# Rebalancing engine work around the phase boundaries: first-layer norm split, causal-mask matmuls, the expert-phase prologue and the closing normalisation

A Trainium2 kernel in raw Bass, reviewed for correctness before it was run.

## The reference

~~~python
import numpy as np
import jax
import jax.numpy as jnp
def _softmax(x, axis=-1):
    return jax.nn.softmax(x, axis=axis)
def _gelu(x):
    return jax.nn.gelu(x, approximate=True)
def _silu(x):
    return jax.nn.silu(x)
def _sigmoid(x):
    return jax.nn.sigmoid(x)
def _layernorm(x, axis=-1, eps=1e-05):
    m = jnp.mean(x, axis=axis, keepdims=True)
    v = jnp.var(x, axis=axis, keepdims=True)
    return (x - m) / jnp.sqrt(v + eps)
def _scatter_add(tgt, idx, src, axis=0):
    return tgt.at[idx].add(src)
def _segment_sum(src, seg, n):
    return jax.ops.segment_sum(src, seg, n)
kernel_name = 'mk_sandwich_d1_jaxref_r8_5f1181'
def setup_inputs(seed: int=0):
    np.random.seed(seed)
    _w = jnp.asarray
    def _L0_attn_setup():
        import jax, jax.numpy as jnp
        import numpy as np
        D_MODEL = 256
        N_HEADS = 16
        D_HEAD = D_MODEL // N_HEADS
        key = jax.random.key(seed)
        kx, kq, kk, kv, ko = jax.random.split(key, 5)
        s = 1.0 / np.sqrt(D_MODEL)
        return {'x': jax.random.normal(kx, (4, 256, D_MODEL), dtype=jnp.float32), 'Wq': jax.random.normal(kq, (D_MODEL, D_MODEL), dtype=jnp.float32) * s, 'Wk': jax.random.normal(kk, (D_MODEL, D_MODEL), dtype=jnp.float32) * s, 'Wv': jax.random.normal(kv, (D_MODEL, D_MODEL), dtype=jnp.float32) * s, 'Wo': jax.random.normal(ko, (D_MODEL, D_MODEL), dtype=jnp.float32) * s}
    _L0_attn_in = _L0_attn_setup()
    def _L0_ffn_setup():
        import jax, jax.numpy as jnp
        import numpy as np
        H = 256
        NH = 16
        NOPE = 128
        ROPE = 64
        VD = 128
        QHD = NOPE + ROPE
        E = 16
        I = 176
        TOPK = 4
        NSH = 2
        SHI = I * NSH
        EPS = 1e-06
        B, S = (2, 128)
        def rmsnorm(x, w):
            return x * jax.lax.rsqrt(jnp.mean(x * x, axis=-1, keepdims=True) + EPS) * w
        key = jax.random.key(seed)
        ks = jax.random.split(key, 12)
        sd = lambda fan_in: 1.0 / np.sqrt(fan_in)
        return {'hidden_states': jax.random.normal(ks[0], (B, S, H), jnp.float32), 'positions': jnp.broadcast_to(jnp.arange(S, dtype=jnp.int32), (B, S)), 'ln1_w': jnp.ones((H,), jnp.float32), 'ln2_w': jnp.ones((H,), jnp.float32), 'q_w': jax.random.normal(ks[1], (NH * QHD, H), jnp.float32) * sd(H), 'kv_w': jax.random.normal(ks[2], (NH * (NOPE + VD) + ROPE, H), jnp.float32) * sd(H), 'o_w': jax.random.normal(ks[3], (H, NH * VD), jnp.float32) * sd(NH * VD), 'gate_w': jax.random.normal(ks[4], (E, H), jnp.float32) * sd(H), 'w1': jax.random.normal(ks[5], (E, 2 * I, H), jnp.float32) * sd(H), 'w2': jax.random.normal(ks[6], (E, H, I), jnp.float32) * sd(I), 'sh_gu_w': jax.random.normal(ks[7], (2 * SHI, H), jnp.float32) * sd(H), 'sh_down_w': jax.random.normal(ks[8], (H, SHI), jnp.float32) * sd(SHI)}
    _L0_ffn_in = _L0_ffn_setup()
    _d = {'L0_attn_x': _L0_attn_in['x'], 'L0_attn_Wq': _L0_attn_in['Wq'], 'L0_attn_Wk': _L0_attn_in['Wk'], 'L0_attn_Wv': _L0_attn_in['Wv'], 'L0_attn_Wo': _L0_attn_in['Wo'], 'L0_ffn_positions': _L0_ffn_in['positions'], 'L0_ffn_ln1_w': _L0_ffn_in['ln1_w'], 'L0_ffn_ln2_w': _L0_ffn_in['ln2_w'], 'L0_ffn_q_w': _L0_ffn_in['q_w'], 'L0_ffn_kv_w': _L0_ffn_in['kv_w'], 'L0_ffn_o_w': _L0_ffn_in['o_w'], 'L0_ffn_gate_w': _L0_ffn_in['gate_w'], 'L0_ffn_w1': _L0_ffn_in['w1'], 'L0_ffn_w2': _L0_ffn_in['w2'], 'L0_ffn_sh_gu_w': _L0_ffn_in['sh_gu_w'], 'L0_ffn_sh_down_w': _L0_ffn_in['sh_down_w']}
    _x0 = _d['L0_attn_x']
    _d['L0_attn_x'] = jax.random.normal(jax.random.fold_in(jax.random.key(seed), 1), (4, 512, 256), dtype=_x0.dtype)
    del _x0
    return _d
def reference(L0_attn_x, L0_attn_Wq, L0_attn_Wk, L0_attn_Wv, L0_attn_Wo, L0_ffn_positions, L0_ffn_ln1_w, L0_ffn_ln2_w, L0_ffn_q_w, L0_ffn_kv_w, L0_ffn_o_w, L0_ffn_gate_w, L0_ffn_w1, L0_ffn_w2, L0_ffn_sh_gu_w, L0_ffn_sh_down_w):
    def _L0_attn_ref(x, Wq, Wk, Wv, Wo):
        import jax, jax.numpy as jnp
        import numpy as np
        D_MODEL = 256
        N_HEADS = 16
        D_HEAD = D_MODEL // N_HEADS
        B, S, _ = x.shape
        scale = D_HEAD ** (-0.5)
        def split_heads(t):
            return t.reshape(B, S, N_HEADS, D_HEAD).transpose(0, 2, 1, 3)
        q = split_heads(x @ Wq.T)
        k = split_heads(x @ Wk.T)
        v = split_heads(x @ Wv.T)
        sim = jnp.einsum('bhsd,bhtd->bhst', q, k) * scale
        causal = jnp.tril(jnp.ones((S, S), dtype=bool))
        sim = jnp.where(causal[None, None], sim, -jnp.inf)
        weights = jax.nn.softmax(sim, axis=-1)
        out = jnp.einsum('bhst,bhtd->bhsd', weights, v)
        out = out.transpose(0, 2, 1, 3).reshape(B, S, D_MODEL)
        return out @ Wo.T
    def _L0_ffn_ref(hidden_states, positions, ln1_w, ln2_w, q_w, kv_w, o_w, gate_w, w1, w2, sh_gu_w, sh_down_w):
        import jax, jax.numpy as jnp
        import numpy as np
        H = 256
        NH = 16
        NOPE = 128
        ROPE = 64
        VD = 128
        QHD = NOPE + ROPE
        E = 16
        I = 176
        TOPK = 4
        NSH = 2
        SHI = I * NSH
        EPS = 1e-06
        B, S = (2, 128)
        def rmsnorm(x, w):
            return x * jax.lax.rsqrt(jnp.mean(x * x, axis=-1, keepdims=True) + EPS) * w
        b, s, h = hidden_states.shape
        x = rmsnorm(hidden_states, ln1_w)
        q = jnp.einsum('bsh,dh->bsd', x, q_w).reshape(b, s, NH, QHD)[..., :NOPE]
        kv = jnp.einsum('bsh,dh->bsd', x, kv_w)
        k = kv[..., :NH * NOPE].reshape(b, s, NH, NOPE)
        v = kv[..., NH * NOPE:NH * (NOPE + VD)].reshape(b, s, NH, VD)
        scale = QHD ** (-0.5)
        scores = jnp.einsum('bqnd,bknd->bnqk', q, k) * scale
        causal = jnp.tril(jnp.ones((s, s), bool))
        scores = jnp.where(causal, scores, -1000000000.0)
        p = jax.nn.softmax(scores, axis=-1)
        attn = jnp.einsum('bnqk,bknd->bqnd', p, v).reshape(b, s, NH * VD)
        attn_out = jnp.einsum('bsd,hd->bsh', attn, o_w)
        hid = hidden_states + attn_out
        x2 = rmsnorm(hid, ln2_w).reshape(-1, h)
        logits = x2 @ gate_w.T
        probs = jax.nn.softmax(logits, axis=-1)
        top_w, top_i = jax.lax.top_k(probs, TOPK)
        top_w = top_w / jnp.sum(top_w, axis=-1, keepdims=True)
        wfull = jnp.sum(jax.nn.one_hot(top_i, E, dtype=x2.dtype) * top_w[..., None], axis=1)
        gu = jnp.einsum('th,eih->tei', x2, w1)
        g, u = (gu[..., :I], gu[..., I:])
        act = jax.nn.silu(g) * u
        down = jnp.einsum('tei,ehi->teh', act, w2)
        routed = jnp.einsum('te,teh->th', wfull, down)
        sgu = x2 @ sh_gu_w.T
        sg, su = (sgu[..., :SHI], sgu[..., SHI:])
        shared = jax.nn.silu(sg) * su @ sh_down_w.T
        return hid + (routed + shared).reshape(b, s, h)
    x = L0_attn_x
    x = x + _layernorm(_L0_attn_ref(_layernorm(x, axis=-1), L0_attn_Wq, L0_attn_Wk, L0_attn_Wv, L0_attn_Wo), axis=-1)
    x = x + _layernorm(_L0_ffn_ref(_layernorm(x, axis=-1), L0_ffn_positions, L0_ffn_ln1_w, L0_ffn_ln2_w, L0_ffn_q_w, L0_ffn_kv_w, L0_ffn_o_w, L0_ffn_gate_w, L0_ffn_w1, L0_ffn_w2, L0_ffn_sh_gu_w, L0_ffn_sh_down_w), axis=-1)
    return x
_drawn_inputs = setup_inputs
def setup_inputs(seed=0):
    import zlib
    import numpy as np
    out = dict(_drawn_inputs(seed))
    spreads = {'L0_ffn_ln1_w': (1.0, 0.2), 'L0_ffn_ln2_w': (1.0, 0.2)}
    factors = {}
    for name, (base, spread) in spreads.items():
        noise = np.random.default_rng([zlib.crc32(name.encode()), seed]).standard_normal(out[name].shape)
        drawn = base * np.exp(spread * noise) if base else spread * noise
        out[name] = jnp.asarray(drawn.astype(out[name].dtype))
    for name, factor in factors.items():
        out[name] = (out[name] * factor).astype(out[name].dtype)
    return out
~~~

## The kernel before

This version passed the check below.

Parts that the change does not touch are left out, as marked.

~~~python
from contextlib import ExitStack
import concourse.bass as bass
from concourse import mybir
F32 = mybir.dt.float32
F32R = mybir.dt.float32r
BF16 = mybir.dt.bfloat16
ALU = mybir.AluOpType
ACT = mybir.ActivationFunctionType
AX = mybir.AxisListType
ds = bass.ds
P = 128
HI, LO = 0, 1
PARTS = ((HI, HI), (LO, HI), (HI, LO))
MASKED = -1e30
LN_EPS = 1e-5
RMS_EPS = 1e-6
def run_steps(eng, step, total, period, first, ahead):
    loops = (total - first - ahead) // period
    for k in range(first):
        step(0, k)
    with eng.Fori(0, loops) as it:
        for k in range(first, first + period):
# ... lines 23 to 25 left out
def sandwich_kernel(nc, x_d, qkv1_d, wo1_d, qkvo2_d, ln_w_d, gate_d, moe_d, stack_d, out_d):
    B, TB, D = x_d.shape
    C = D // P
    T = B * TB // P
    TPB = TB // P
    H1, H2 = 16, 2 * qkvo2_d.shape[0]
    DH1 = D // H1
    GH = P // DH1
    G1 = B * H1 // GH
    E = gate_d.shape[2]
    EI = 176
    MG, _, MGC, _ = moe_d.shape
    TOPK = 4
# ... lines 39 to 41 left out
    QOFF = [0]
    for kj in range(TPB):
        QOFF.append(QOFF[-1] + TB - P * kj)
    POFF = [P * qi * (qi + 1) // 2 for qi in range(TPB + 1)]
    CAUSAL = QOFF[TPB]
    ctx = ExitStack()
    with ctx:
        def sb(stack, name, shape, dt=F32):
            return stack.enter_context(nc.sbuf_tensor(name, shape, dt))
        def sem(name):
            return ctx.enter_context(nc.semaphore(name))
        bank = [ctx.enter_context(nc.psum_tensor(f"bank{i}", [P, 512], F32)) for i in range(8)]
# ... lines 54 to 150 left out
        PT1_BANK, STK_BANK, O1_BANK = (3, 4), (5, 6), 7
        def s1(t):
            return bank[S1_BANK[t]][:, S1_COL[t]:S1_COL[t] + P * (TPB - t)]
        def s2(t):
# ... lines 155 to 170 left out
        NE = MG * PER3
        SHC = 2 * EI // P
        SHU = SHC * B
# ... lines 174 to 185 left out
        def _(sp):
# ... lines 187 to 208 left out
            with sp.Fori(1, MG) as g:
                sp.wait_ge(e_split, g * MGC)
                sp.dma_start(raw_moe[:, :, :], moe_d[ds(g, 1)].rearrange("a p c n -> p (a c) n"))\
                    .then_inc(e_raw, 16)
# ... lines 213 to 221 left out
        def _(pool):
            pool.memset(ident[:, :], 0.0).then_inc(const, 1)
            pool.memset(mask_f[:, :], 0.0).then_inc(const, 1)
            pool.wait_ge(const, 2)
# ... lines 226 to 229 left out
            pool.wait_ge(const, 4)
            pool.tensor_copy(ident_b[:, :], ident[:, :]).then_inc(const, 1)
            pool.tensor_copy(mask_b[:, :], mask_f[:, :]).then_inc(const, 1)
            for i, cols in enumerate((slice(0, 2 * D), slice(2 * D, 3 * D))):
                pool.wait_ge(ph1_wh, i + 1)
                pool.tensor_tensor(qkv1_hl[:, LO, :, cols], qkv1[:, :, cols], f32(qkv1_hl[:, HI, :, cols]),
                                   ALU.subtract).then_inc(ph1_wl, 1)
            meet(pool, 0)
            pool.memset(v1_pad[:, :, :, :], 0.0).then_inc(a1_zero, 1)
# ... lines 239 to 244 left out
            def split2(raw, hi, lo, count, done):
                pool.tensor_copy(hi, raw).then_inc(b_half, 1)
                pool_wait(pool, b_half, count)
                pool.tensor_tensor(lo, raw, f32(hi), ALU.subtract).then_inc(done, 1)
            def split_qk(head, count):
                split2(*(w[:, 0:4 * C * P].rearrange("p (i h n) -> p i h n", i=2, h=2)[:, :, head, :]
# ... lines 251 to 263 left out
                if isinstance(n, int) and n >= N1:
                    return
                if not isinstance(n, int) or (n >= 2 and n + GH - 2 < N1):
                    pool_wait(pool, a1_pv, (n - 1) * TPB)
                    fill_v(it + (k + GH - 2) // GH, (k - 2) % GH)
            run_steps(pool, step1, N1, GH, 2, GH - 2)
            meet(pool, 1)
            pool.wait_ge(m_y, T // 2)
            pool.memset(acc[:, :, :], 0.0).then_inc(b_acc0, 1)
            for b in (1, 3):
                pool.wait_ge(m_u, TPB * (b + 1))
                tiles = slice(TPB * b, TPB * (b + 1))
                pool.tensor_tensor(x_sb[:, tiles, :], x_sb[:, tiles, :], mid_sb[:, tiles, :], ALU.add)\
                    .then_inc(m_x1, 1)
            pool.wait_ge(m_rms, 1)
            for i in range(T):
                pool.tensor_scalar(hs[:, i, :], x_sb[:, i, :], sm[:, 0, i:i + 1], sm[:, 1, i:i + 1],
                                   ALU.subtract, ALU.mult).then_inc(m_hs, 1)
            def step2(it, k):
                n = it * PER2 + k
# ... lines 284 to 303 left out
            pool.memset(f32(wT[:, :]), 0.0).then_inc(r_zero, 1)
            def split_moe(c, count):
                pool_wait(pool, e_half, count)
                pool.tensor_tensor(moe_hl[:, c, LO, :], raw_moe[:, c, :], f32(moe_hl[:, c, HI, :]),
                                   ALU.subtract).then_inc(e_split, 1)
            def take_rows(g, c):
                pool.tensor_copy(sel_c[:, c, :], sel_f[:, g, c, :]).then_inc(e_sel, 1)
            def all_rows(g0, g1):
                pool.memset(sel_f[:, g0:g1, :, :], 1.0).then_inc(r_sel, 1)
            def bound_rows(g0, g1, half, first_edge, count):
                pool.wait_ge(r_sel, count)
                part = sel_f[32 * half:32 * half + 32, g0:g1, :, :].rearrange("p g c n -> p (g c n)")
                skipped = g0 * MGC * P
                base, sign = (skipped, 1) if first_edge else (EI - 1 - skipped, -1)
                pool.affine_select(out=part, in_=part, compare_op=ALU.is_ge, fill=0.0, base=base,
                                   pattern=[[sign, (g1 - g0) * MGC * P]], channel_multiplier=-sign * EI)\
                    .then_inc(r_sel, 1)
            pool_wait(pool, e_raw, 16)
            for c in range(SHC):
                split_moe(c, c + 1)
            pool.wait_ge(r_tp, T // 2)
            pool.memset(acc[:, :, :], 0.0).then_inc(r_zero, 1)
            all_rows(0, 1)
            for i in range(4):
                bound_rows(0, 1, i // 2, i % 2 == 0, i + 1)
            pool.wait_ge(r_sel, 5)
            for c in range(SHC, MGC):
                take_rows(0, c)
                split_moe(c, c + 1)
            def step3(it, k):
                n = it * PER3 + k
                static = isinstance(n, int)
                if not static or n < NE:
                    pool_wait(pool, e_hh, n + 1)
                    pool.tensor_tensor(h_hl[:, k % 2, LO, :], h_t[:, k % 2, :], f32(h_hl[:, k % 2, HI, :]),
                                       ALU.subtract).then_inc(e_hlo, 1)
                if static and n == 0:
                    all_rows(1, MG)
                if static and 1 <= n <= 4:
                    pool.wait_ge(e_hlo, n + 1)
                    bound_rows(1, MG, (n - 1) // 2, n % 2 == 1, n + 5)
                    pool.wait_ge(r_sel, n + 6)
                m = k - 2
                if m >= 0 and place(m)[0] == B - 1 and (not static or it + m // PER3 + 1 < MG):
                    c = place(m)[1]
                    pool_wait(pool, e_raw, it * 16 + 16 * (m // PER3 + 2))
                    pool_wait(pool, e_dn, (n - 1) * C)
                    take_rows(it + (m // PER3 + 1), c)
                    split_moe(c, it * MGC + (MGC * (m // PER3 + 1) + c + 1))
            run_steps(pool, step3, NE + 2, PER3, PER3 + 2, 4)
            for b in range(B - 1):
                pool.wait_ge(f_u, TPB * (b + 1))
                tiles = slice(TPB * b, TPB * (b + 1))
                pool.tensor_tensor(u_out[:, tiles, :], u_out[:, tiles, :], x_sb[:, tiles, :], ALU.add)\
                    .then_inc(f_out, 1)
        @block.scalar
        def _(act):
            roots = [0]
            def take_root(cols=slice(0, T)):
                roots[0] += 1
                act.wait_ge(root_in, roots[0])
                act.activation(sm[:, 5, cols], sm[:, 3, cols], ACT.Sqrt).then_inc(root, 1)
            def take_xT1(b):
                for c in range(C):
                    act.wait_ge(ph1_tp, b * C + (c + 1))
                    if b >= 2:
                        act.wait_ge(ph1_mm, (b - 1) * 6)
                    act.activation(xT1[:, b % 2, HI, c, :], bank[c][:, :], ACT.Copy).then_inc(ph1_xT, 1)
            take_root(slice(0, TPB))
            act.wait_ge(w1_in, 16)
            for cols in (slice(0, 2 * D), slice(2 * D, 3 * D)):
                act.activation(qkv1_hl[:, HI, :, cols], qkv1[:, :, cols], ACT.Copy).then_inc(ph1_wh, 1)
            take_xT1(0)
            take_root(slice(TPB, T))
            for b in range(B):
                for m in range(4):
                    dst, scale = (q1_hl, SCALE1) if m < 2 else (k1_hl, 1.0)
                    act.wait_ge(ph1_mm, b * 6 + (m + 1))
                    act.activation(dst[:, b * 2 + m % 2, HI, :], bank[2 + m][:, :], ACT.Copy, scale=scale)\
                       .then_inc(ph1_hi, 1)
                if b == 0:
                    act.wait_ge(sel_in, 16)
                    act.activation(sel[:, :], sel_raw[:, :], ACT.Copy).then_inc(sel_ok, 1)
                if b + 1 < B:
                    take_xT1(b + 1)
                else:
                    act.wait_ge(gate_in, 16)
                    act.activation(gate_hl[:, :, HI, :], gate_raw[:, :, :], ACT.Copy).then_inc(gate_ok, 1)
                for i in range(2):
                    act.wait_ge(ph1_mm, b * 6 + (5 + i))
# ... lines 394 to 399 left out
            def take_stack(m_par, count):
                for w in range(2):
                    act.wait_ge(a1_sel, count + w + 1)
                    act.activation(stk[:, m_par, w, :], bank[STK_BANK[w]][:, :], ACT.Copy).then_inc(a1_stk, 1)
            def step1(it, k):
                n = it * GH + k
# ... lines 406 to 431 left out
                if softmax:
                    exp(2)
                    exp(3)
                if k % 2 == 0 and (not static or n // 2 + 1 < N1 // 2):
                    if not static or n >= 2:
                        act.wait_ge(a1_s, n * TPB)
                    take_stack((k // 2 + 1) % 2, n + 2)
            run_steps(act, step1, N1 + 1, GH, 2, 5)
            meet(act, 1)
            take_root()
            act.wait_ge(m_nrm, 1)
            for i in range(T):
                act.activation(mid_sb[:, i, :], bank[i // 2][:, D * (i % 2):D * (i % 2 + 1)], ACT.Identity,
                               bias=sm[:, 7, i:i + 1], scale=sm[:, 1, i:i + 1]).then_inc(m_u, 1)
            take_root()
            take_root()
            act.wait_ge(small_in, 16)
            act.wait_ge(m_rms, 1)
            def norm_half(b):
                for i in (TPB * b + 2, TPB * b + 3):
                    act.activation(mid_sb[:, i, :], x_sb[:, i, :], ACT.Identity, bias=sm[:, 7, i:i + 1],
                                   scale=sm[:, 9, i:i + 1]).then_inc(m_xna, 1)
            def take_xT(b):
                for c in range(C):
                    act.wait_ge(m_tp, b * C + c + 1)
                    act.activation(xT[:, HI, c, TB * b:TB * (b + 1)], bank[(b * C + c) % 4][:, :], ACT.Copy,
                                   scale=ln_w[:, 0, c:c + 1]).then_inc(m_hi, 1)
            for b in range(B):
# ... lines 460 to 463 left out
            def step2(it, k):
# ... lines 465 to 477 left out
                if prev:
                    for t in range(TPB):
# ... lines 480 to 483 left out
                        act.activation(pT2[:, HI, QOFF[kj]:QOFF[kj + 1]], bank[t][:, 0:TB - P * kj],
                                       ACT.Copy).then_inc(b_pth, 1)
                if here:
                    for t in range(TPB):
# ... lines 488 to 495 left out
                    for t in range(TPB):
                        qi = TPB - 1 - t
                        pt = p2[:, k % 2, POFF[qi]:POFF[qi + 1]]
                        act.activation(pt, pt, ACT.Copy, scale=stat2[:, 2, k % 2, t:t + 1]).then_inc(b_norm, 1)
                if prev:
                    act.wait_ge(b_pv, n * TPB)
                    if not static or n >= 2:
                        act.wait_ge(b_e, (n - 1) * C)
                    act.activation(o2[:, HI, :], bank[7][:, :], ACT.Copy).then_inc(b_oh, 1)
            run_steps(act, step2, N2 + 2, PER2, 4, 4)
            meet(act, 2)
            def moe_hi(c):
                act.activation(moe_hl[:, c, HI, :], raw_moe[:, c, :], ACT.Copy).then_inc(e_half, 1)
            act.wait_ge(e_raw, 16)
            for c in range(SHC):
                moe_hi(c)
            for i in range(T):
                act.wait_ge(r_hid, i // 2 + 1)
                act.activation(xn2[:, i, :], hs[:, i, :], ACT.Square, accum_out=sm[:, 10, i:i + 1]).then_inc(r_sq, 1)
            take_root()
            act.wait_ge(r_rms, 1)
            act.wait_ge(r_sq, T)
            def norm_half(b):
                for i in (TPB * b + 2, TPB * b + 3):
                    act.activation(xn2[:, i, :], hs[:, i, :], ACT.Copy, scale=sm[:, 1, i:i + 1]).then_inc(r_xna, 1)
            def take_xT(b):
                for c in range(C):
                    act.wait_ge(r_tp2, b * C + c + 1)
                    act.activation(xT[:, HI, c, TB * b:TB * (b + 1)], bank[b * C + c][:, :], ACT.Copy,
                                   scale=ln_w[:, 1, c:c + 1]).then_inc(r_hi, 1)
            for b in range(B):
                norm_half(b)
                if b:
                    take_xT(b - 1)
            take_xT(B - 1)
            for c in range(SHC, MGC):
                moe_hi(c)
            def take_weights(b):
                act.wait_ge(r_tp3, b + 1)
                act.activation(wT[0:E + 2, TB * b:TB * (b + 1)], bank[4 if b == 0 else 5][0:E + 2, :], ACT.Copy)\
                   .then_inc(r_wh, 1)
            def step3(it, k):
                n = it * PER3 + k
                static = isinstance(n, int)
                m = k - 2
                if m >= 0 and place(m)[0] == B - 1 and (not static or it + m // PER3 + 1 < MG):
                    act.wait_ge(e_raw, it * 16 + 16 * (m // PER3 + 2))
                    act.wait_ge(e_dn, (n - 1) * C)
                    moe_hi(place(m)[1])
                if static and n >= NE:
                    return
                act.wait_ge(e_g, n + 1)
                act.activation(h_s[:, k % 2, :], bank[k % 2][:, :], ACT.Silu).then_inc(e_silu, 1)
                act.wait_ge(e_h, n + 1)
                if not static or n >= 2:
                    act.wait_ge(e_dn, (n - 1) * C)
                act.activation(h_hl[:, k % 2, HI, :], h_t[:, k % 2, :], ACT.Copy).then_inc(e_hh, 1)
                if static and n == 0:
                    for b in range(B):
                        act.wait_ge(r_row, b + 1)
                        act.activation(lgT[:, TB * b:TB * (b + 1)], bank[4 + b % 2][0:2 * E, :], ACT.Copy)\
                           .then_inc(r_lgT, 1)
                if static and n == 1:
                    act.wait_ge(r_lg, 1)
                    act.activation(pr[:, :, :], bank[5][:, :].rearrange("p (t a e) -> p t a e", t=T, a=2)[:, :, 1, :],
                                   ACT.Copy).then_inc(r_lgl, 1)
                    act.wait_ge(r_sub, 1)
                    act.activation(pr[:, :, :], lg[:, :, :], ACT.Exp).then_inc(r_exp, 1)
                if static and n == SHU - 1:
                    act.wait_ge(r_zero, 1)
                    take_weights(0)
                    take_weights(1)
                if static and SHU <= n < SHU + B - 2:
                    take_weights(n - SHU + 2)
            run_steps(act, step3, NE, PER3, PER3 + 2, 3)
            take_root(slice(0, TPB * (B - 1)))
            take_root(slice(TPB * (B - 1), T))
            act.wait_ge(f_nrm, 1)
            for i in range(TPB * (B - 1)):
                act.activation(u_out[:, i, :], hs[:, i, :], ACT.Identity, bias=sm[:, 7, i:i + 1],
                               scale=sm[:, 1, i:i + 1]).then_inc(f_u, 1)
        @block.vector
        def _(dve):
            links = [0]
            def link(*instructions):
                for ins in instructions:
                    ins.then_inc(chain, 1)
                links[0] += len(instructions)
                dve.wait_ge(chain, links[0])
            roots = [0]
            mean, rstd, dif, var, tmp, rt, sq = (sm[:, i, :] for i in (0, 1, 2, 3, 4, 5, 6))
            def rsqrt(dst, cols):
                roots[0] += 1
# ... lines 589 to 593 left out
                link(dve.tensor_tensor(dst[:, cols], dst[:, cols], tmp[:, cols], ALU.mult))
            def row_stats(eps, square_mean=False, cols=slice(0, T)):
                mean_, dif_, var_, sq_, st = (a[:, cols] for a in (mean, dif, var, sq, st6))
                link(dve.tensor_tensor(mean_, st[:, :, 1], st[:, :, 4], ALU.add),
# ... lines 598 to 614 left out
            def norm(b):
                if b >= 2:
                    dve.wait_ge(ph1_tp, (b - 1) * C)
                for j in range(TPB):
                    i = b * TPB + j
                    dve.tensor_scalar(xn1[:, b % 2, j, :], x_sb[:, i, :], mean[:, i:i + 1], rstd[:, i:i + 1],
                                      ALU.subtract, ALU.mult).then_inc(ph1_xn, 1)
            load_stats(0)
            row_stats(LN_EPS, cols=slice(0, TPB))
            norm(0)
            for b in range(B):
                for c in range(C):
                    dve.wait_ge(ph1_xT, b * C + (c + 1))
                    dve.tensor_tensor(xT1[:, b % 2, LO, c, :], bank[c][:, :], f32(xT1[:, b % 2, HI, c, :]),
                                      ALU.subtract).then_inc(ph1_tlo, 1)
                if b == 0:
                    for later_b in range(1, B):
# ... lines 632 to 645 left out
            def step1(it, k):
# ... lines 647 to 649 left out
                def row_max(t):
                    qi = TPB - 1 - t
                    dve.wait_ge(a1_s, n * TPB + (t + 1 if t < 2 else TPB))
                    dve.tensor_reduce(stat1[:, 0, k % 2, t:t + 1], s1(t), AX.X, ALU.max,
                                      negate=True).then_inc(a1_max, 1)
                def take_pt(t):
                    kj = TPB - 1 - t
# ... lines 657 to 670 left out
                if softmax:
                    for i, (first, last) in enumerate(((0, 1), (1, TPB))):
# ... lines 673 to 676 left out
                        for t in range(first, last):
                            qi = TPB - 1 - t
                            pt = p1[:, k % 2, POFF[qi]:POFF[qi + 1]]
                            dve.tensor_scalar(pt, pt, stat1[:, 2, k % 2, t:t + 1], None, ALU.mult)\
                               .then_inc(a1_norm, 1)
# ... lines 682 to 684 left out
            run_steps(dve, step1, N1 + 1, GH, 2, 5)
            meet(dve, 1)
            for g in range(T // 2):
                dve.wait_ge(m_y, g + 1)
                link(*[dve.bn_stats(st6[:, 2 * g + r, :], bank[g][:, D * r:D * (r + 1)]) for r in range(2)])
            row_stats(LN_EPS)
            offset, rr, rms_scale = (sm[:, i, :] for i in (7, 8, 9))
            dve.scalar_tensor_tensor(offset, mean, -1.0, rstd, ALU.mult, ALU.mult).then_inc(m_nrm, 1)
            def add_u(b):
                dve.wait_ge(m_u, TPB * (b + 1))
                tiles = slice(TPB * b, TPB * (b + 1))
                link(dve.tensor_tensor(x_sb[:, tiles, :], x_sb[:, tiles, :], mid_sb[:, tiles, :], ALU.add))
            def x1_stats(b):
                link(*[dve.bn_stats(st6[:, i, :], x_sb[:, i, :]) for i in range(TPB * b, TPB * (b + 1))])
            add_u(0)
            x1_stats(0)
            add_u(2)
            dve.wait_ge(m_x1, 1)
            x1_stats(1)
            x1_stats(2)
            dve.wait_ge(m_x1, 2)
            x1_stats(3)
            row_stats(LN_EPS)
            link(dve.tensor_tensor(tmp, rstd, rstd, ALU.mult))
            link(dve.scalar_tensor_tensor(var, var, -LN_EPS, tmp, ALU.add, ALU.mult))
            dve.tensor_scalar(var, var, RMS_EPS, None, ALU.add).then_inc(root_in, 1)
            rsqrt(rr, slice(0, T))
            link(dve.tensor_tensor(rms_scale, rstd, rr, ALU.mult))
            dve.scalar_tensor_tensor(offset, mean, -1.0, rms_scale, ALU.mult, ALU.mult).then_inc(m_rms, 1)
            dve.wait_ge(small_in, 16)
            def norm_half(b):
                for i in (TPB * b, TPB * b + 1):
                    dve.tensor_scalar(mid_sb[:, i, :], x_sb[:, i, :], mean[:, i:i + 1], rms_scale[:, i:i + 1],
                                      ALU.subtract, ALU.mult).then_inc(m_xnd, 1)
            def take_xT(b):
                for c in range(C):
                    dve.wait_ge(m_hi, b * C + c + 1)
                    cols = slice(TB * b, TB * (b + 1))
                    dve.scalar_tensor_tensor(xT[:, LO, c, cols], bank[(b * C + c) % 4][:, :], ln_w[:, 0, c:c + 1],
                                             f32(xT[:, HI, c, cols]), ALU.mult, ALU.subtract).then_inc(m_lo, 1)
            for b in range(B):
                norm_half(b)
# ... lines 727 to 729 left out
            def step2(it, k):
# ... lines 731 to 733 left out
                if here:
                    for i in range(3):
                        dve.wait_ge(b_hi, n * 3 + (i + 1))
                        hi, lo = (v2_half(k, HI), v2_half(k, LO)) if i == 2 else (qk2[:, i, HI, :], qk2[:, i, LO, :])
                        dve.scalar_tensor_tensor(lo, bank[4 + i][:, :], SCALE2 if i == 0 else 1.0,
                                                 f32(hi), ALU.mult, ALU.subtract).then_inc(b_lo, 1)
                if prev:
                    for t in range(TPB):
                        kj = TPB - 1 - t
                        dve.wait_ge(b_pth, n * TPB + (t + 1 - TPB))
                        dve.tensor_tensor(pT2[:, LO, QOFF[kj]:QOFF[kj + 1]], bank[t][:, 0:TB - P * kj],
                                          f32(pT2[:, HI, QOFF[kj]:QOFF[kj + 1]]), ALU.subtract).then_inc(b_ptl, 1)
                if here:
                    for t in range(TPB):
                        dve.wait_ge(b_s, n * TPB + (t + 1))
                        dve.tensor_reduce(stat2[:, 0, k % 2, t:t + 1], s2(t), AX.X,
                                          ALU.max, negate=True).then_inc(b_max, 1)
                if not static or n >= 2:
                    b = (k - 2) // 2 % B
# ... lines 753 to 772 left out
            dve.wait_ge(r_sq, T)
            dve.tensor_scalar(var, sm[:, 10, :], 1.0 / D, RMS_EPS, ALU.mult, ALU.add).then_inc(root_in, 1)
            dve.wait_ge(root_in, roots[0] + 1)
            rsqrt(rstd, slice(0, T))
            dve.memset(wtok[:, :, 0:2], 1.0).then_inc(r_rms, 1)
            def norm_half2(b):
                for i in (TPB * b, TPB * b + 1):
                    dve.tensor_scalar(xn2[:, i, :], hs[:, i, :], rstd[:, i:i + 1], None, ALU.mult).then_inc(r_xn, 1)
            def take_xT2(b):
                for c in range(C):
                    dve.wait_ge(r_hi, b * C + c + 1)
                    cols = slice(TB * b, TB * (b + 1))
                    dve.scalar_tensor_tensor(xT[:, LO, c, cols], bank[b * C + c][:, :], ln_w[:, 1, c:c + 1],
                                             f32(xT[:, HI, c, cols]), ALU.mult, ALU.subtract).then_inc(r_lo, 1)
            for b in range(B):
                norm_half2(b)
# ... lines 789 to 794 left out
            def logits_less_max():
# ... lines 796 to 798 left out
                link(dve.tensor_reduce(col, lg[:, :, :], AX.X, ALU.max))
                dve.tensor_tensor(lg[:, :, :], lg[:, :, :], wide(col), ALU.subtract).then_inc(r_sub, 1)
            def probabilities():
                dve.wait_ge(r_exp, 1)
# ... lines 803 to 827 left out
            def take_weights(b):
                dve.wait_ge(r_wh, b + 1)
                cols = slice(TB * b, TB * (b + 1))
                dve.tensor_tensor(wT[32:32 + E + 2, cols], bank[4 if b == 0 else 5][0:E + 2, :], f32(wT[0:E + 2, cols]),
                                  ALU.subtract).then_inc(r_wl, 1)
            def final_tiles(g, bank_):
                dve.wait_ge(f_tp, g + 1)
# ... lines 835 to 901 left out
        def _(pe):
            def product(out, pairs, start=True, stop=True, **kw):
                for i, (a, b) in enumerate(pairs):
                    ins = pe.matmul(out, a, b, start=start and i == 0, stop=stop and i == len(pairs) - 1, **kw)
                return ins
            def mask_diagonal(scores, qi):
                pe.matmul(scores[:, P * qi:P * (qi + 1)], ident_b[:, :], mask_b[:, :], start=True, stop=False,
                          skip_group_check=True)
# ... lines 910 to 944 left out
            def stack(g, pair):
                for w, src in enumerate((q1_hl, k1_hl)):
                    product(bank[STK_BANK[w]][:, :],
                            [(sel[:, P * (4 * pair + 2 * w + a):P * (4 * pair + 2 * w + a + 1)], src[:, g, a, :])
                             for a in (HI, LO)]).then_inc(a1_sel, 1)
            def step1(it, k):
                n = it * GH + k
# ... lines 952 to 955 left out
                    stack(0, 0)
                def scores(t):
                    qi = TPB - 1 - t
                    rows = slice(64 * (k % 2), 64 * (k % 2) + 64)
                    if t == 0:
                        pe.wait_ge(a1_stk, n + (2 - k % 2))
                    if not static or n >= 1:
                        pe.wait_ge(a1_exp, n * TPB + (t + 1 if t < 2 else TPB) - TPB)
                    m = (k // 2) % 2
                    mask_diagonal(s1(t), qi)
                    pe.matmul(s1(t), stk[rows, m, 0, P * qi:P * (qi + 1)], stk[rows, m, 1, 0:P * (qi + 1)],
                              start=False, stop=True, skip_group_check=True).then_inc(a1_s, 1)
                def turn(t):
                    kj = TPB - 1 - t
                    pe.wait_ge(a1_norm, n * TPB + (t + 1 - TPB))
                    if not static or n >= 2 or t >= 2:
                        taken = a1_pta if t % 2 else a1_ptd
                        pe.wait_ge(taken, n * 2 + (t // 2 - 2))
                    for qi in range(kj, TPB):
                        ins = pe.transpose(bank[PT1_BANK[t % 2]][:, P * (qi - kj):P * (qi - kj + 1)],
                                           p1[:, (k - 1) % 2, POFF[qi] + P * kj:POFF[qi] + P * (kj + 1)],
                                           ident[:, :])
                    ins.then_inc(a1_t, 1)
                def values_of(t):
# ... lines 980 to 985 left out
                    pe.matmul(bank[O1_BANK][:, P * kj:TB], v1_pad[:, kj, prev, :], pT1[:, QOFF[kj]:QOFF[kj + 1]],
                              start=(prev == 0 and t == 0), stop=(prev == GH - 1 and t == TPB - 1),
                              skip_group_check=True).then_inc(a1_pv, 1)
                if values:
                    turn(0)
# ... lines 991 to 1031 left out
            def step2(it, k):
# ... lines 1033 to 1045 left out
                def scores(t):
# ... lines 1047 to 1050 left out
                    product(s2(t),
                            [(qk2[:, 0, s, P * qi:P * (qi + 1)], qk2[:, 1, m, 0:P * (qi + 1)]) for s, m in PARTS],
                            start=False, skip_group_check=True).then_inc(b_s, 1)
                def values_of(t):
                    kj = TPB - 1 - t
# ... lines 1056 to 1093 left out
                if not static or n >= 2:
# ... lines 1095 to 1097 left out
                    for c in range(C):
                        pe.wait_ge(b_lo, n * 3 + (c + 1) if here else N2 * 3)
                        if not static or n >= 3:
                            pe.wait_ge(b_acc, n * C + (c + 1 - 3 * C))
                        product(bank[4 + c][:, :], [(wo2_hl[:, s, D * head + P * c:D * head + P * (c + 1)], o2[:, m, :])
                                                    for s, m in PARTS]).then_inc(b_e, 1)
                if here:
# ... lines 1105 to 1108 left out
                        scores(t)
                if prev:
                    for t in range(TPB):
                        values_of(t)
            run_steps(pe, step2, N2 + 2, PER2, 4, 4)
            meet(pe, 2)
            for g in range(T // 2):
                turn_acc(g, bank[g], r_tp)
            pe.wait_ge(r_hid, T // 2)
            for b in range(B):
                pe.wait_ge(r_xn, 2 * (b + 1))
                pe.wait_ge(r_xna, 2 * (b + 1))
                for c in range(C):
                    for j in range(TPB):
                        ins = pe.transpose(bank[b * C + c][:, P * j:P * (j + 1)],
                                           xn2[:, TPB * b + j, P * c:P * (c + 1)], ident[:, :])
                    ins.then_inc(r_tp2, 1)
            def turn_weights(b):
                if b == 0:
                    pe.wait_ge(r_w, 1)
                if b >= 2:
                    pe.wait_ge(r_wl, b)
                for j in range(TPB):
                    ins = pe.transpose(bank[4 if b == 0 else 5][0:E + 2, P * j:P * (j + 1)], wtok[:, TPB * b + j, :],
                                       ident[:, :])
                ins.then_inc(r_tp3, 1)
            def step3(it, k):
                n = it * PER3 + k
                static = isinstance(n, int)
                b, c, opens, _, _ = place(k)
                cols = slice(TB * b, TB * (b + 1))
                def up(out, first):
                    return product(out, [(moe_hl[:, c, s, first + P * d:first + P * (d + 1)], xT[:, m, d, cols])
                                         for d in range(C) for s, m in PARTS])
                if not static or n < NE:
                    if b == 0:
                        pe.wait_ge(e_split, it * MGC + (MGC * (k // PER3) + c + 1))
                    if static and n == 0:
                        pe.wait_ge(r_lo, C)
                    if not static or n >= 2:
                        pe.wait_ge(e_silu, n - 1)
                    up(bank[k % 2][:, :], 0).then_inc(e_g, 1)
                    if k >= SHU:
                        if not static or n > SHU:
                            pe.wait_ge(e_sw, n - SHU)
                        if static and n < PER3 and opens:
                            pe.wait_ge(r_wl, b + 1)
                        pe.matmul(bank[4][:, :], sel_c[:, c, :], wT[:, cols], start=True, stop=True).then_inc(e_w, 1)
                    if static and n == 0:
                        pe.wait_ge(r_lo, 2 * C)
                    if not static or n >= 2:
                        pe.wait_ge(e_h, n - 1)
                    up(bank[2 + k % 2][:, :], C * P).then_inc(e_u, 1)
                if not static or n >= 1:
                    _, cc, opens, closes, runs = place(k - 1)
                    pe.wait_ge(e_hlo, n * 1)
                    for d in range(C):
                        if opens and (not static or n > 1):
                            pe.wait_ge(e_acc, it * (C * B) + C * runs)
                        product(bank[6 + d][:, :],
                                [(moe_hl[:, cc, s, 2 * C * P + P * d:2 * C * P + P * (d + 1)],
                                  h_hl[:, (k - 1) % 2, m, :]) for s, m in PARTS],
                                start=opens, stop=closes).then_inc(e_dn, 1)
                if static and n == 0:
                    pe.wait_ge(gate_lo, 1)
                    pe.wait_ge(r_lo, C * B)
                    for b in range(B):
                        if b >= 2:
                            pe.wait_ge(r_lgT, b - 1)
                        product(bank[4 + b % 2][0:2 * E, :],
                                [(gate_hl[:, d, :, :].rearrange("p a e -> p (a e)"), xT[:, m, d, TB * b:TB * (b + 1)])
                                 for d in range(C) for m in (HI, LO)]).then_inc(r_row, 1)
                if static and n == 1:
                    pe.wait_ge(r_lgT, B)
                    for i in range(T):
                        ins = pe.transpose(bank[5][:, 2 * E * i:2 * E * (i + 1)], lgT[:, P * i:P * (i + 1)],
                                           ident[0:2 * E, 0:2 * E])
                    ins.then_inc(r_lg, 1)
                if static and n == SHU - 1:
                    turn_weights(0)
                    turn_weights(1)
                if static and SHU <= n < SHU + B - 2:
                    turn_weights(n - SHU + 2)
                r = n - (NE - PER3) if static else 0
                if r > MGC and r < PER3 and r % MGC in (1, 2):
                    g = 2 * (r // MGC - 1) + r % MGC - 1
                    pe.wait_ge(e_acc, C * (B * MG + r // MGC))
                    if g:
                        pe.wait_ge(f_y, g)
# ... lines 1198 to 1202 left out
def kernel(**inputs):
# ... lines 1204 to 1207 left out
    D = x.shape[2]
    C = D // P
# ... lines 1210 to 1228 left out
    EI, SI = w1.shape[1] // 2, sh2.shape[1]
    MG, MGC = 5, 5
# ... lines 1231 to 1248 left out
    args = [nc.dram_tensor(n, a.shape, mybir.dt.from_np(a.dtype), kind="ExternalInput").ap()
            for n, a in arrays.items()]
    out = nc.dram_tensor("out_0", x.shape, F32, kind="ExternalOutput").ap()
# ... lines 1252 to 1254 left out
~~~

## The change

The change shortens the serial stretches between the three phases. The Vector engine normalises the last batch of layer one itself, so the Scalar engine has 12 tiles instead of 16, and dummy Sqrt activations bring the square-root table in early. In phase one a single matmul seeds both short diagonal masks. In the expert phase the last transposes, half of the gate logits and the splits of chunks 2 to 4 move into the first steps, and at the end the scaling of the first 12 tiles goes ahead of the second square root.

~~~diff
--- before.py
+++ after.py
@@ -269,9 +269,9 @@
             run_steps(pool, step1, N1, GH, 2, GH - 2)
             meet(pool, 1)
             pool.wait_ge(m_y, T // 2)
             pool.memset(acc[:, :, :], 0.0).then_inc(b_acc0, 1)
-            for b in (1, 3):
+            for b in (1, 2):
                 pool.wait_ge(m_u, TPB * (b + 1))
                 tiles = slice(TPB * b, TPB * (b + 1))
                 pool.tensor_tensor(x_sb[:, tiles, :], x_sb[:, tiles, :], mid_sb[:, tiles, :], ALU.add)\
                     .then_inc(m_x1, 1)
@@ -328,9 +328,8 @@
                 bound_rows(0, 1, i // 2, i % 2 == 0, i + 1)
             pool.wait_ge(r_sel, 5)
             for c in range(SHC, MGC):
                 take_rows(0, c)
-                split_moe(c, c + 1)
             def step3(it, k):
                 n = it * PER3 + k
                 static = isinstance(n, int)
                 if not static or n < NE:
@@ -342,8 +341,10 @@
                 if static and 1 <= n <= 4:
                     pool.wait_ge(e_hlo, n + 1)
                     bound_rows(1, MG, (n - 1) // 2, n % 2 == 1, n + 5)
                     pool.wait_ge(r_sel, n + 6)
+                if static and 5 <= n < 5 + MGC - SHC:
+                    split_moe(n - 5 + SHC, n - 5 + SHC + 1)
                 m = k - 2
                 if m >= 0 and place(m)[0] == B - 1 and (not static or it + m // PER3 + 1 < MG):
                     c = place(m)[1]
                     pool_wait(pool, e_raw, it * 16 + 16 * (m // PER3 + 2))
@@ -362,8 +363,10 @@
             def take_root(cols=slice(0, T)):
                 roots[0] += 1
                 act.wait_ge(root_in, roots[0])
                 act.activation(sm[:, 5, cols], sm[:, 3, cols], ACT.Sqrt).then_inc(root, 1)
+            def load_root_table():
+                act.activation(sm[:, 11, 0:1], ident[:, 0:1], ACT.Sqrt)
             def take_xT1(b):
                 for c in range(C):
                     act.wait_ge(ph1_tp, b * C + (c + 1))
                     if b >= 2:
@@ -437,11 +440,12 @@
                         act.wait_ge(a1_s, n * TPB)
                     take_stack((k // 2 + 1) % 2, n + 2)
             run_steps(act, step1, N1 + 1, GH, 2, 5)
             meet(act, 1)
+            load_root_table()
             take_root()
             act.wait_ge(m_nrm, 1)
-            for i in range(T):
+            for i in range(T - TPB):
                 act.activation(mid_sb[:, i, :], bank[i // 2][:, D * (i % 2):D * (i % 2 + 1)], ACT.Identity,
                                bias=sm[:, 7, i:i + 1], scale=sm[:, 1, i:i + 1]).then_inc(m_u, 1)
             take_root()
             take_root()
@@ -505,8 +509,9 @@
             run_steps(act, step2, N2 + 2, PER2, 4, 4)
             meet(act, 2)
             def moe_hi(c):
                 act.activation(moe_hl[:, c, HI, :], raw_moe[:, c, :], ACT.Copy).then_inc(e_half, 1)
+            load_root_table()
             act.wait_ge(e_raw, 16)
             for c in range(SHC):
                 moe_hi(c)
             for i in range(T):
@@ -527,10 +532,8 @@
                 norm_half(b)
                 if b:
                     take_xT(b - 1)
             take_xT(B - 1)
-            for c in range(SHC, MGC):
-                moe_hi(c)
             def take_weights(b):
                 act.wait_ge(r_tp3, b + 1)
                 act.activation(wT[0:E + 2, TB * b:TB * (b + 1)], bank[4 if b == 0 else 5][0:E + 2, :], ACT.Copy)\
                    .then_inc(r_wh, 1)
@@ -545,17 +548,19 @@
                 if static and n >= NE:
                     return
                 act.wait_ge(e_g, n + 1)
                 act.activation(h_s[:, k % 2, :], bank[k % 2][:, :], ACT.Silu).then_inc(e_silu, 1)
+                if static and n < B // 2:
+                    for b in (2 * n, 2 * n + 1):
+                        act.wait_ge(r_row, b + 1)
+                        act.activation(lgT[:, TB * b:TB * (b + 1)], bank[4 + b % 2][0:2 * E, :], ACT.Copy)\
+                           .then_inc(r_lgT, 1)
                 act.wait_ge(e_h, n + 1)
                 if not static or n >= 2:
                     act.wait_ge(e_dn, (n - 1) * C)
                 act.activation(h_hl[:, k % 2, HI, :], h_t[:, k % 2, :], ACT.Copy).then_inc(e_hh, 1)
-                if static and n == 0:
-                    for b in range(B):
-                        act.wait_ge(r_row, b + 1)
-                        act.activation(lgT[:, TB * b:TB * (b + 1)], bank[4 + b % 2][0:2 * E, :], ACT.Copy)\
-                           .then_inc(r_lgT, 1)
+                if static and 2 <= n < 2 + MGC - SHC:
+                    moe_hi(n - 2 + SHC)
                 if static and n == 1:
                     act.wait_ge(r_lg, 1)
                     act.activation(pr[:, :, :], bank[5][:, :].rearrange("p (t a e) -> p t a e", t=T, a=2)[:, :, 1, :],
                                    ACT.Copy).then_inc(r_lgl, 1)
@@ -568,13 +573,13 @@
                 if static and SHU <= n < SHU + B - 2:
                     take_weights(n - SHU + 2)
             run_steps(act, step3, NE, PER3, PER3 + 2, 3)
             take_root(slice(0, TPB * (B - 1)))
-            take_root(slice(TPB * (B - 1), T))
             act.wait_ge(f_nrm, 1)
             for i in range(TPB * (B - 1)):
                 act.activation(u_out[:, i, :], hs[:, i, :], ACT.Identity, bias=sm[:, 7, i:i + 1],
                                scale=sm[:, 1, i:i + 1]).then_inc(f_u, 1)
+            take_root(slice(TPB * (B - 1), T))
         @block.vector
         def _(dve):
             links = [0]
             def link(*instructions):
@@ -690,21 +695,22 @@
             row_stats(LN_EPS)
             offset, rr, rms_scale = (sm[:, i, :] for i in (7, 8, 9))
             dve.scalar_tensor_tensor(offset, mean, -1.0, rstd, ALU.mult, ALU.mult).then_inc(m_nrm, 1)
             def add_u(b):
-                dve.wait_ge(m_u, TPB * (b + 1))
                 tiles = slice(TPB * b, TPB * (b + 1))
                 link(dve.tensor_tensor(x_sb[:, tiles, :], x_sb[:, tiles, :], mid_sb[:, tiles, :], ALU.add))
             def x1_stats(b):
                 link(*[dve.bn_stats(st6[:, i, :], x_sb[:, i, :]) for i in range(TPB * b, TPB * (b + 1))])
+            link(*[dve.tensor_scalar(mid_sb[:, i, :], bank[i // 2][:, D * (i % 2):D * (i % 2 + 1)], mean[:, i:i + 1],
+                                     rstd[:, i:i + 1], ALU.subtract, ALU.mult) for i in range(T - TPB, T)])
+            add_u(3)
+            x1_stats(3)
+            dve.wait_ge(m_u, TPB)
             add_u(0)
             x1_stats(0)
-            add_u(2)
-            dve.wait_ge(m_x1, 1)
-            x1_stats(1)
-            x1_stats(2)
-            dve.wait_ge(m_x1, 2)
-            x1_stats(3)
+            for b in (1, 2):
+                dve.wait_ge(m_x1, b)
+                x1_stats(b)
             row_stats(LN_EPS)
             link(dve.tensor_tensor(tmp, rstd, rstd, ALU.mult))
             link(dve.scalar_tensor_tensor(var, var, -LN_EPS, tmp, ALU.add, ALU.mult))
             dve.tensor_scalar(var, var, RMS_EPS, None, ALU.add).then_inc(root_in, 1)
@@ -961,9 +967,14 @@
                         pe.wait_ge(a1_stk, n + (2 - k % 2))
                     if not static or n >= 1:
                         pe.wait_ge(a1_exp, n * TPB + (t + 1 if t < 2 else TPB) - TPB)
                     m = (k // 2) % 2
-                    mask_diagonal(s1(t), qi)
+                    if t < 2:
+                        mask_diagonal(s1(t), qi)
+                    elif t == 2:
+                        pe.matmul(bank[S1_BANK[2]][:, P:3 * P], ident_b[:, :],
+                                  mask_b[:, :].unsqueeze(1).to_broadcast([P, 2, P]), start=True, stop=False,
+                                  skip_group_check=True)
                     pe.matmul(s1(t), stk[rows, m, 0, P * qi:P * (qi + 1)], stk[rows, m, 1, 0:P * (qi + 1)],
                               start=False, stop=True, skip_group_check=True).then_inc(a1_s, 1)
                 def turn(t):
                     kj = TPB - 1 - t
@@ -1114,16 +1125,24 @@
             meet(pe, 2)
             for g in range(T // 2):
                 turn_acc(g, bank[g], r_tp)
             pe.wait_ge(r_hid, T // 2)
-            for b in range(B):
+            def turn_xn(b):
                 pe.wait_ge(r_xn, 2 * (b + 1))
                 pe.wait_ge(r_xna, 2 * (b + 1))
                 for c in range(C):
                     for j in range(TPB):
                         ins = pe.transpose(bank[b * C + c][:, P * j:P * (j + 1)],
                                            xn2[:, TPB * b + j, P * c:P * (c + 1)], ident[:, :])
                     ins.then_inc(r_tp2, 1)
+            for b in range(B - 1):
+                turn_xn(b)
+            def logits(b):
+                if b >= 2:
+                    pe.wait_ge(r_lgT, b - 1)
+                product(bank[4 + b % 2][0:2 * E, :],
+                        [(gate_hl[:, d, :, :].rearrange("p a e -> p (a e)"), xT[:, m, d, TB * b:TB * (b + 1)])
+                         for d in range(C) for m in (HI, LO)]).then_inc(r_row, 1)
             def turn_weights(b):
                 if b == 0:
                     pe.wait_ge(r_w, 1)
                 if b >= 2:
@@ -1154,12 +1173,16 @@
                         if static and n < PER3 and opens:
                             pe.wait_ge(r_wl, b + 1)
                         pe.matmul(bank[4][:, :], sel_c[:, c, :], wT[:, cols], start=True, stop=True).then_inc(e_w, 1)
                     if static and n == 0:
+                        turn_xn(B - 1)
                         pe.wait_ge(r_lo, 2 * C)
                     if not static or n >= 2:
                         pe.wait_ge(e_h, n - 1)
                     up(bank[2 + k % 2][:, :], C * P).then_inc(e_u, 1)
+                if static and n == 1:
+                    logits(2)
+                    logits(3)
                 if not static or n >= 1:
                     _, cc, opens, closes, runs = place(k - 1)
                     pe.wait_ge(e_hlo, n * 1)
                     for d in range(C):
@@ -1171,14 +1194,10 @@
                                 start=opens, stop=closes).then_inc(e_dn, 1)
                 if static and n == 0:
                     pe.wait_ge(gate_lo, 1)
                     pe.wait_ge(r_lo, C * B)
-                    for b in range(B):
-                        if b >= 2:
-                            pe.wait_ge(r_lgT, b - 1)
-                        product(bank[4 + b % 2][0:2 * E, :],
-                                [(gate_hl[:, d, :, :].rearrange("p a e -> p (a e)"), xT[:, m, d, TB * b:TB * (b + 1)])
-                                 for d in range(C) for m in (HI, LO)]).then_inc(r_row, 1)
+                    logits(0)
+                    logits(1)
                 if static and n == 1:
                     pe.wait_ge(r_lgT, B)
                     for i in range(T):
                         ins = pe.transpose(bank[5][:, 2 * E * i:2 * E * (i + 1)], lgT[:, P * i:P * (i + 1)],
~~~

## The check

The check is the build for the chip, then a run in the instruction-level simulator with its race detector on. The run must end, and the outputs must be finite and agree with the reference within bounds. The ways it can end:

A. it passes
B. a data race: two accesses to the same memory (SBUF, PSUM or DRAM) that nothing orders, a PSUM bank conflict among them
C. a semaphore race: a wait that different increments can meet, or an increment or clear that is not ordered with a wait and can change what the wait sees
D. deadlock or hang: instructions wait on each other for ever, whether the build finds the cycle, the simulator stops, or the run times out
E. NaN or inf turns up in an output or on the way
F. wrong values: finite, but they differ from the reference by more than the check allows
G. a read of memory that was never written or still holds another tile's data, or an access out of bounds
H. the build refuses the kernel: no space, an operand or instruction that the hardware rules do not allow, or a check of the builder such as low-precision accumulation
I. the chip stops the program with an error

## The review, before the run

Sizes: B=4, T=16, TPB=4, C=2, MG=MGC=5, SHC=2. These give SHU=8, PER3=20 and NE=100.

**Closing roots, least trusted.** The Scalar engine now runs root 1, waits `act.wait_ge(f_nrm, 1)`, does 12 activations, then runs root 2. This is live only if the Vector engine raises `f_nrm` before its second `rsqrt` blocks on `root`. That code is not shown. The activations use only columns 0 to 11, and the roots are split at `TPB * (B - 1)`, so raising `f_nrm` right after the first `row_stats` is the natural layout. The reverse order would deadlock. The new overlap touches disjoint columns of `sm` and disjoint tiles of `hs`.

**Layer-one norm.** The Scalar engine raises `m_u` to 12. Pool waits for 8 and 12, and Vector waits for 4, so no visible wait for 16 remains. Vector reads banks 6 and 7 after its own `m_y` waits, while Scalar reads banks 0 to 5. The `mid_sb` writes, `add_u(3)` and `x1_stats(3)` are each linked. The second `row_stats` overwrites `mean` and `rstd` only after `m_x1` reaches 2. That count implies `m_u` at 12, so every Scalar read of `rstd` and `offset` is finished.

**Paired mask.** The waits for t=2 and t=3 are the same, `n*TPB`. Writing t=3's diagonal at t=2 therefore still follows every exp of the previous head. The shared wait also shows that t=2 and t=3 share a bank. With t=3 starting at column 256, the diagonals are 128:256 and 256:384, which is `P:3 * P`. By the Trainium skill's PSUM page, a start matmul clears the bits of the whole bank. Columns 0:128 are then overwritten and both diagonals accumulate. No start falls between the two score matmuls in that bank. A 3-D stride-0 moving operand against a 2-D output is a small builder risk.

**Transposes of batch 3.** `turn_xn(B - 1)` now follows the first `up`, which needs `e_split` 1 and `r_lo` 2. Neither depends on batch 3. Banks 6 and 7 are next written by the down product at n=1. By then PE has waited for `r_lo` 8 and for `e_hlo` 1, so both readers are done.

**Logits.** PE at n=0 raises `r_row` to 2. Scalar at n=0 copies banks 4 and 5, raising `r_lgT` to 2, before waiting on `e_h`. PE at n=1 waits for `r_lgT` 1 and 2, reuses the banks and raises `r_row` to 4. Scalar at n=1 then reaches `r_lgT` 4, and PE transposes into bank 5. No cycle: PE waits on nothing from Scalar n=1 before `logits(3)`.

**Expert splits.** `e_half` goes 2, then 3, 4, 5 at Scalar n=2,3,4. Pool's splits at n=5,6,7 wait for 3, 4, 5 and raise `e_split` to 5. PE needs 3, 4, 5 at n=8,9,10. The next raw load waits for `e_split` 5, and the first waits for `e_raw` 32 come at k=8 (m=6, batch 3). Pool reaches 5 at n=7, so this stalls but does not deadlock. The order must be batch-major. The final wait `C * (B * MG + r // MGC)` confirms it: 20 runs precede the last group, which is 8 in group 0 and 4 in each of groups 1 to 3. A chunk-major order would have hung at k=5. `sel_c` is still ordered by a later Pool `e_split`.

**Dummy Sqrt.** It reads `ident`, written long before the meeting point, and writes `sm[:, 11, 0:1]`. No visible code reads row 11 by that index. The allocation is hidden and unchanged, so it must already have 12 rows. Having no semaphore is harmless because nothing consumes the value. Sqrt of 0 and 1 is finite.

**Numerics.** Subtract-then-multiply replaces scale-plus-bias for four tiles, which is equivalent within rounding.

Chances: A 0.70, B 0.05, C 0.01, D 0.11, E 0.01, F 0.03, G 0.02, H 0.06, I 0.01.

Forecast: A

## The result

The version passed the check.

## An earlier try

An earlier version of this change failed with a data race:

~~~text
RaceCondition: Single-core race (core 0)
WRITE(sm) without proper synchronization with prior op WRITE(sm) which is Activation instruction #495, but this WRITE is only synchronized with Activation instructions through #494.
Prior Instruction I-1244 : ACT Activation wait:S[fence1]>=5 out=[dt.float32@sm_set+80:[[192, 128], [1, 1]]] in=[dt.float32@sm_set+80:[[192, 128], [1, 1]], 0, 1, 0] func=ActivationFunctionType.Sqrt 
Current Instruction I-1246 : ACT Activation wait:S[root_in]>=3 out=[dt.float32@sm_set+80:[[192, 128], [1, 16]]] in=[dt.float32@sm_set+48:[[192, 128], [1, 16]], 0, 1, 0] func=ActivationFunctionType.Sqrt  update:S[root]++1
~~~

From that version to this one:

~~~diff
--- before.py
+++ after.py
@@ -359,19 +359,19 @@
                     .then_inc(f_out, 1)
         @block.scalar
         def _(act):
             roots = [0]
             def take_root(cols=slice(0, T)):
                 roots[0] += 1
                 act.wait_ge(root_in, roots[0])
                 act.activation(sm[:, 5, cols], sm[:, 3, cols], ACT.Sqrt).then_inc(root, 1)
             def load_root_table():
-                act.activation(sm[:, 5, 0:1], sm[:, 5, 0:1], ACT.Sqrt)
+                act.activation(sm[:, 11, 0:1], ident[:, 0:1], ACT.Sqrt)
             def take_xT1(b):
                 for c in range(C):
                     act.wait_ge(ph1_tp, b * C + (c + 1))
                     if b >= 2:
                         act.wait_ge(ph1_mm, (b - 1) * 6)
                     act.activation(xT1[:, b % 2, HI, c, :], bank[c][:, :], ACT.Copy).then_inc(ph1_xT, 1)
             take_root(slice(0, TPB))
             act.wait_ge(w1_in, 16)
             for cols in (slice(0, 2 * D), slice(2 * D, 3 * D)):
~~~

## Which parts matter

Each of these was run through the same check:

- the change without its part at lines 531 to 557 (from `for c in range(SHC, MGC):`) of the kernel before: passed the check
- the change without its part at lines 1126 to 1180 (from `def turn_weights(b):`) of the kernel before: deadlocked ("DeadlockException: Deadlock detected! / simulate(): machine quiescent with 56 timeline(s) still parked — deadlock: /   core 0 I-2218: parked on SemWait { wait: SyncWait { sync_type: semaphore, id: 172, ant_name: Some("r_tp2"), wait_mode: sem_ge_imm, wait_value: Some(1), wait_reg: None }, receive_overhead_ns: 8 }")

## Why

The version builds, ends, and agrees with the reference with the race detector on. Some of the ordering lies in omitted lines, so part of what follows is inferred.

**Dummy Sqrt.** The earlier try decides this place. It wrote `sm[:, 5, 0:1]` with no increment, and the next `take_root` writes `sm[:, 5, cols]`. That instruction waits only for `root_in>=3`, which comes from Vector. The detector found it synchronised with Activation instructions "only" through #494, while the dummy is #495. Program order on Scalar did not count, so two writes to one row were a race.

The fix writes `sm[:, 11, 0:1]` from `ident[:, 0:1]`. The message also settles that row 11 exists: +80 for row 5 means 16 columns a row, and a partition step of 192 means 12 rows. Both calls write the same element. Between them lie signalled activations such as those raising `m_u`, and `meet(act, 2)`. That these order the pair is inferred from the pass, because `meet` is omitted.

**Layer-one norm.** Scalar raises `m_u` to 12. Pool waits for 8 and 12, Vector for 4. `for b in (1, 2):` is essential: the old `(1, 3)` would wait for 16 and hang (not run). When the tiles are normalised, Scalar reads banks 0 to 5, Vector 6 and 7. Before the second `row_stats` rewrites `mean` and `rstd`, `dve.wait_ge(m_x1, b)` has reached 2. That implies `m_u` at 12, so Scalar's reads are over.

**Paired mask.** At t=2 and t=3 the `a1_exp` wait is the same, `n * TPB`, so t=3's columns may be written at t=2. Vector's `row_max` waits for all four scores when t is 2 or 3. The Trainium skill's PSUM page says a start matmul clears the bits of the whole bank. Columns 0:128 are then overwritten and both diagonals accumulate. Masking only `P:2 * P` would leave t=3's diagonal unmasked (not run).

**Batch 3 and the logits.** `turn_xn(B - 1)` stands before PE's `pe.wait_ge(r_lo, C * B)`. Placed after it, PE would wait for 8 lows that need `r_tp2` 8 from that same later call (not run). PE raises `r_row` to 2 at n=0. Scalar copies both, and PE at n=1 reuses banks 4 and 5 after `r_lgT` 1 and 2.

The run without lines 531 to 557 passes. So neither Scalar's earlier logit copies nor the later `moe_hi` calls are needed to pass this check beside the rest.

The run without lines 1126 to 1180 proves less. It keeps `def turn_xn(b):` but removes both calls. In code order, Scalar's `act.wait_ge(r_tp2, b * C + c + 1)` first asks for 1 in `take_xT(0)`, and the only visible increment sits in the uncalled function. The hang is a missing producer; it does not test where batch 3 or the logits were placed.

**Splits.** Pool splits chunks 2, 3 and 4 at n=5, 6, 7 with `e_half` 3, 4, 5. With batch-major order, Scalar at n=8 waits for `e_raw` 32 before raising `e_hh` 9. The reload waits for `e_split` 5. One step later, the last split would stand behind Pool's wait for `e_hh` 9, closing a cycle (not run). There is no spare step.

**Closing.** The pass shows that `f_nrm` does not depend on the second root; the code that raises it is omitted.

The evidence does not settle whether any of these moves saves time.

## On a chip

The Trainium skill's ScalarE page says the chip evaluates Sqrt from a spline table with a loose error budget. The same page says a back-end pass puts a table load before each activation that needs one. Nothing shown tells whether the dummy Sqrt then saves time.

## The review in hindsight

The forecast was right. The counts that decided it hold: `m_u` at 12 against waits of 8, 12 and 4, and all five splits done by Pool's n=7.

One step was weak: "Having no semaphore is harmless because nothing consumes the value." Readers are not the only hazard. The earlier try raced with no reader involved, because a later Scalar write hit the same row. The review should have asked who else writes row 11, and noticed that `load_root_table()` is called twice on the same element. Apart from the dummy's own write, it mentions only reads of that row.

It also called the expert reload a stall that "does not deadlock", which is correct, without saying that, with one split a step after Pool's `e_hh` wait, the window n=5, 6, 7 is the last that avoids the cycle under the order it derived (not run).

## What to carry to other kernels

When a dummy instruction is added for a side effect, check its output against later writes as well as reads, on its own engine too: in the earlier try an unsignalled write followed by another write on the same engine was reported as a race. When a loop body becomes a function, check that calls cover every trip: the run without the calls parked on `r_tp2` at value 1. When two matmul groups share a PSUM bank, remember that a start matmul clears the written bits of the whole bank on the quadrants it writes, the other group's bits included. Check that no start falls between a group's first matmul and its last accumulating one: two separate mask starts ahead of both scores would make the first group's score overwrite its mask.
